# A change to a kernel

A Trainium2 kernel in Tile for eight cores. Each change is traced through the code before it is run; then its result is given, and at the end why.

## The inputs

From the reference program:

~~~python
kernel_name = 'mk_adj_preln_d2_adj_512_76e627'
~~~

The reference program's inputs, by name, type and shape, before any split over the cores:

~~~text
x: bfloat16 [4096, 512]
adj: bfloat16 [4096, 4096]
L0_gnn_W: bfloat16 [512, 512]
L1_gnn_weight: bfloat16 [512, 512]
L1_gnn_bias: bfloat16 [512]
L1_gnn_node_w: bfloat16 [512, 1]
L1_gnn_edge_w: bfloat16 [512, 512]
~~~

## The kernel

This version passes the check below.

~~~python
from concourse import bass, mybir, masks
AF = mybir.ActivationFunctionType
OP = mybir.AluOpType
AX = mybir.AxisListType
BF = mybir.dt.bfloat16
F32 = mybir.dt.float32
NB = 4
CLIP = 0.99999988079071044921875
ZMAX = 8.31776618957519531250
LNSET = "natural_log_exp_and_others"
def input_shard_spec():
    c = ("core_a", "core_b", "hbm")
    return {"x": (c, None), "adj": (c, None)}
def kernel(tc, ins, outs):
    nc = tc.nc
    x, adj, out = ins["x"], ins["adj"], outs[0]
    with (
        tc.sbuf_pool(name="st", bufs=1) as st,
        tc.sbuf_pool(name="wk", bufs=1) as wk,
        tc.sbuf_pool(name="ov", bufs=1) as ov,
        tc.psum_pool(name="ps", bufs=1) as ps,
        tc.tile_pool(name="dr", bufs=1, space=bass.MemoryType.DRAM) as dr,
    ):
        xs = st.tile([128, NB, 512], BF, name="xs")
        w0 = ov.tile([128, 4, 512], BF, name="w0", offset=20480)
        we = st.tile([128, 4, 512], BF, name="we")
        w1 = st.tile([128, 4, 512], BF, name="w1")
        nw = st.tile([128, 512], BF, name="nw")
        bi = st.tile([128, 512], BF, name="bi")
        ab = [st.tile([128, 8, NB, 128], BF, name="ab%d" % b) for b in range(NB)]
        idb = st.tile([128, 128], BF, name="idb")
        idf = st.tile([128, 128], F32, name="idf")
        onf = st.tile([128, 128], F32, name="onf")
        cst = st.tile([128, 2], F32, name="cst")
        heA = [st.tile([128, 8, 512], BF, name="heA%d" % b) for b in range(NB)]
        supA = [st.tile([128, 8, 514], BF, name="supA%d" % b) for b in range(NB)]
        x2 = [st.tile([128, 512], F32, name="x2_%d" % b) for b in range(NB)]
        heS = [st.tile([128, 512], BF, name="heS%d" % b) for b in range(NB)]
        supS = [st.tile([128, 514], BF, name="supS%d" % b) for b in range(NB)]
        at = [ov.tile([128, 32, 128], BF, name="at%d" % b, offset=b * 8192) for b in range(NB)]
        xA = [ov.tile([128, 8, 516], BF, name="xA%d" % k, offset=32768 + k * 8256) for k in range(NB)]
        oD = [dr.tile([1024, 512], BF, name="oD%d" % b) for b in range(NB)]
        nc.sync.dma_start(out=xs[:], in_=x.rearrange("(k p) d -> p k d", p=128))
        nc.sync.dma_start(out=w0[:], in_=ins["L0_gnn_W"].rearrange("(k p) d -> p k d", p=128))
        for b in range(NB):
            nc.sync.dma_start(out=ab[b][:].rearrange("p r k c -> p (r k c)"), in_=adj[b * 128:(b + 1) * 128, :])
        nc.sync.dma_start(out=we[:], in_=ins["L1_gnn_edge_w"].rearrange("(k p) d -> p k d", p=128))
        nc.sync.dma_start(out=w1[:], in_=ins["L1_gnn_weight"].rearrange("(k p) d -> p k d", p=128))
        nc.sync.dma_start(out=nw[:], in_=ins["L1_gnn_node_w"][:, :].rearrange("d o -> o d").broadcast_to([128, 512]))
        nc.sync.dma_start(out=bi[:], in_=ins["L1_gnn_bias"][:].unsqueeze(0).broadcast_to([128, 512]))
        masks.make_identity(nc, idb[:])
        masks.make_identity(nc, idf[:])
        nc.vector.memset(onf[:], 1.0)
        nc.vector.memset(cst[:, 0:1], 1e-5)
        nc.vector.memset(cst[:, 1:2], 1.0)
        eps, one = cst[:, 0:1], cst[:, 1:2]
        nc.scalar.preload_act_table_set(LNSET)
        def small(name, n=1, bufs=2):
            return wk.tile([128, n], F32, name=name, tag=name, bufs=bufs)
        def tr_ps(name):
            return ps.tile([128, 1024], BF, name=name, tag="tr", bufs=2)
        def acc_ps(name):
            return ps.tile([128, 512], F32, name=name, tag="acc", bufs=4)
        def mm_ps(name):
            return ps.tile([128, 512], F32, name=name, tag="mm", bufs=2)
        shared = [t[:] for t in (*xA, *heA, *supA, *oD)]
        with tc.collective(replica_groups=[list(range(8))], shared_outs=shared, sems=16) as cc:
            sx, sh, ss, so = (cc.sems[4 * i:4 * i + 4] for i in range(4))
            def gather(dst, src, sem, pat="R p f -> S p R f"):
                n = cc.remote_dma_broadcast_einops(dst, src, remote_sem=sem, repeat=pat)
                cc.wait_inc(sem, n, acquire=[dst])
            mv = small("mv", 2 * NB, 1)
            hh = small("hh", NB, 1)
            qq = small("qq", NB, 1)
            mxp = []
            for k in range(NB):
                s6 = small("s6", 6)
                nc.vector.bn_stats(s6[:], xs[:, k, :])
                nc.vector.bn_aggr(mv[:, 2 * k:2 * k + 2], s6[:])
                h = wk.tile([128, 512], BF, name="h", tag="h", bufs=2)
                nc.vector.tensor_scalar(h[:], xs[:, k, :], mv[:, 2 * k:2 * k + 1], 0.0, op0=OP.subtract, op1=OP.max)
                tp = tr_ps("tpx")
                for d in range(4):
                    nc.tensor.transpose(tp[:, d * 128:(d + 1) * 128], h[:, d * 128:(d + 1) * 128], idb[:])
                hT = wk.tile([128, 512], BF, name="hT", tag="hT", bufs=2)
                nc.vector.tensor_copy(hT[:], tp[:, 0:512])
                jk = wk.tile([128, 512], BF, name="jk", tag="jk", bufs=1)
                nc.vector.tensor_tensor_reduce(jk[:], h[:], h[:], 1.0, 0.0, OP.mult, OP.add, accum_out=hh[:, k:k + 1])
                mp = acc_ps("mxp")
                for d in range(4):
                    nc.tensor.matmul(mp[:], hT[:, d * 128:(d + 1) * 128], w0[:, d, :], start=d == 0, stop=d == 3)
                jk2 = wk.tile([128, 512], BF, name="jk2", tag="jk2", bufs=1)
                nc.scalar.activation(jk2[:], mp[:], AF.Square, accum_out=qq[:, k:k + 1])
                mxp.append(mp)
            vv = mv[:].rearrange("p (k t) -> p k t", t=2)[:, :, 1]
            lnv = small("lnv0", NB, 1)
            nc.scalar.activation(lnv[:], vv, AF.Ln, bias=eps)
            r2 = small("r2", NB, 1)
            nc.scalar.activation(r2[:], lnv[:], AF.Exp, scale=-1.0)
            rs = small("rs0", NB, 1)
            nc.scalar.activation(rs[:], lnv[:], AF.Exp, scale=-0.5)
            xn2 = small("xn2", NB, 1)
            nc.vector.tensor_mul(xn2[:], hh[:], r2[:])
            nc.vector.tensor_scalar_max(xn2[:], xn2[:], 1e-20)
            lx = small("lx", NB, 1)
            nc.scalar.activation(lx[:], xn2[:], AF.Ln)
            cx = small("cx", NB, 1)
            nc.scalar.activation(cx[:], lx[:], AF.Exp, scale=0.5)
            nc.vector.tensor_scalar_min(cx[:], cx[:], CLIP)
            l1 = small("l1", NB, 1)
            l2 = small("l2", NB, 1)
            nc.scalar.activation(l1[:], cx[:], AF.Ln, bias=one)
            nc.scalar.activation(l2[:], cx[:], AF.Ln, bias=one, scale=-1.0)
            ar = small("ar", NB, 1)
            nc.vector.tensor_sub(ar[:], l1[:], l2[:])
            mn2 = small("mn2", NB, 1)
            nc.vector.tensor_mul(mn2[:], qq[:], r2[:])
            nc.vector.tensor_scalar_max(mn2[:], mn2[:], 1e-20)
            lm = small("lm", NB, 1)
            nc.scalar.activation(lm[:], mn2[:], AF.Ln)
            rmn = small("rmn", NB, 1)
            nc.scalar.activation(rmn[:], lm[:], AF.Exp, scale=-0.5)
            rat = small("rat", NB, 1)
            nc.vector.tensor_sub(rat[:], lm[:], lx[:])
            nc.scalar.activation(rat[:], rat[:], AF.Exp, scale=0.5)
            yy = small("yy", NB, 1)
            nc.vector.scalar_tensor_tensor(yy[:], rat[:], 0.5, ar[:], op0=OP.mult, op1=OP.mult)
            th = small("th", NB, 1)
            nc.scalar.activation(th[:], yy[:], AF.Tanh)
            nc.vector.scalar_tensor_tensor(th[:], mn2[:], 1e-20, th[:], op0=OP.is_gt, op1=OP.mult)
            ga = small("ga", NB, 1)
            nc.vector.tensor_mul(ga[:], th[:], th[:])
            nc.vector.tensor_scalar(ga[:], ga[:], -0.5, 0.5, op0=OP.mult, op1=OP.add)
            nc.vector.reciprocal(ga[:], ga[:])
            nc.vector.tensor_scalar_max(ga[:], ga[:], 1e-15)
            gm = small("gm", NB, 1)
            nc.vector.tensor_scalar_add(gm[:], ga[:], -1.0)
            cf = small("cf", NB, 1)
            nc.vector.tensor_mul(cf[:], ga[:], th[:])
            nc.vector.tensor_mul(rmn[:], rmn[:], rs[:])
            nc.vector.tensor_mul(cf[:], cf[:], rmn[:])
            for k in range(NB):
                sx_k = ov.tile([128, 516], BF, name="xsend%d" % k, offset=24576 + k * 1056)
                nc.vector.tensor_scalar_mul(sx_k[:, 0:256], mxp[k][:, 0:256], cf[:, k:k + 1])
                nc.scalar.mul(sx_k[:, 260:516], mxp[k][:, 256:512], cf[:, k:k + 1])
                nc.vector.tensor_copy(sx_k[:, 256:257], gm[:, k:k + 1])
                nc.vector.tensor_sub(sx_k[:, 257:258], gm[:, k:k + 1], sx_k[:, 256:257])
                nc.vector.memset(sx_k[:, 258:260], 1.0)
                gather(xA[k][:], sx_k[:], sx[k])
            def trans(b):
                for k in range(NB):
                    tp = tr_ps("tpa")
                    for r in range(8):
                        nc.tensor.transpose(tp[:, r * 128:(r + 1) * 128], ab[b][:, r, k, :], idb[:])
                    dst = at[b][:, k * 8:(k + 1) * 8, :].rearrange("p r c -> p (r c)")
                    if k % 2:
                        nc.scalar.copy(dst, tp[:])
                    else:
                        nc.vector.tensor_copy(dst, tp[:])
            def aggr(bs):
                acc = {b: (acc_ps("accL"), acc_ps("accR")) for b in bs}
                for k in range(NB):
                    for b in bs:
                        for r in range(8):
                            lw = at[b][:, k * 8 + r, :]
                            s, e = k + r == 0, k * 8 + r == 31
                            nc.tensor.matmul(acc[b][0][:, 0:259], lw, xA[k][:, r, 0:259], start=s, stop=e)
                            nc.tensor.matmul(acc[b][1][:, 0:256], lw, xA[k][:, r, 260:516], start=s, stop=e)
                return acc
            nsc = [small("nsc%d" % b, 1, 1) for b in range(NB)]
            def mid(b, accs):
                aL, aR = accs
                nom = wk.tile([128, 512], F32, name="nom", tag="nom", bufs=2)
                da = small("da", 3)
                nc.vector.tensor_copy(da[:, 1:3], aL[:, 257:259])
                nc.vector.tensor_add(da[:, 0:1], aL[:, 256:257], da[:, 1:2])
                nc.vector.tensor_copy(nom[:, 0:256], aL[:, 0:256])
                nc.vector.tensor_copy(nom[:, 256:512], aR[:, 0:256])
                u = wk.tile([128, 512], F32, name="u", tag="u", bufs=1)
                n2 = small("n2")
                nc.scalar.activation(u[:], nom[:], AF.Square, accum_out=n2[:])
                pos = small("pos")
                rd = small("rd")
                t0 = small("t0")
                t1 = small("t1")
                nc.vector.tensor_scalar(pos[:], da[:, 0:1], 0.0, None, op0=OP.is_ge)
                nc.vector.tensor_scalar(pos[:], pos[:], 2.0, -1.0, op0=OP.mult, op1=OP.add)
                nc.vector.tensor_mul(t0[:], da[:, 0:1], pos[:])
                nc.vector.tensor_scalar_max(t0[:], t0[:], 1e-10)
                nc.vector.reciprocal(t0[:], t0[:])
                nc.vector.tensor_mul(rd[:], t0[:], pos[:])
                q2 = small("q2", 2)
                nc.vector.tensor_scalar(q2[:, 1:2], n2[:], rd[:], rd[:], op0=OP.mult, op1=OP.mult)
                nc.vector.tensor_scalar(q2[:, 0:1], q2[:, 1:2], -1.0, 1.0, op0=OP.mult, op1=OP.add)
                nc.vector.tensor_scalar_max(q2[:, 0:1], q2[:, 0:1], 1e-10)
                nc.vector.tensor_scalar_max(q2[:, 1:2], q2[:, 1:2], 1e-37)
                lq = small("lq", 2)
                nc.scalar.preload_act_table_set(LNSET)
                nc.scalar.activation(lq[:], q2[:], AF.Ln)
                sq = small("sq", 2)
                nc.scalar.activation(sq[:], lq[:], AF.Exp, scale=0.5)
                f = small("f")
                nc.vector.tensor_scalar_add(f[:], sq[:, 0:1], 1.0)
                nc.vector.reciprocal(f[:], f[:])
                na = small("na")
                nc.vector.tensor_scalar(na[:], f[:], sq[:, 1:2], 1e-10, op0=OP.mult, op1=OP.max)
                c = small("c")
                nc.vector.tensor_scalar_min(c[:], na[:], CLIP)
                la = small("la")
                lb = small("lb")
                nc.scalar.activation(la[:], c[:], AF.Ln, bias=one)
                nc.scalar.activation(lb[:], c[:], AF.Ln, bias=one, scale=-1.0)
                nc.vector.tensor_mul(t1[:], f[:], rd[:])
                nc.vector.reciprocal(na[:], na[:])
                nc.vector.tensor_mul(t1[:], t1[:], na[:])
                z = small("z")
                nc.vector.tensor_sub(z[:], la[:], lb[:])
                nc.vector.scalar_tensor_tensor(z[:], z[:], 0.5, da[:, 2:3], op0=OP.mult, op1=OP.mult)
                nc.vector.tensor_scalar(z[:], z[:], ZMAX, -ZMAX, op0=OP.min, op1=OP.max)
                kz = small("kz")
                nc.vector.tensor_mul(kz[:], z[:], t1[:])
                nc.scalar.activation(u[:], nom[:], AF.Relu, scale=kz[:])
                su = small("su")
                jk2 = wk.tile([128, 512], BF, name="jk2", tag="jk2", bufs=1)
                nc.scalar.activation(jk2[:], u[:], AF.Square, accum_out=su[:])
                nc.vector.tensor_scalar_max(su[:], su[:], 1e-20)
                lu = small("lu")
                nc.scalar.activation(lu[:], su[:], AF.Ln)
                un = small("un")
                nc.scalar.activation(un[:], lu[:], AF.Exp, scale=0.5)
                ru = small("ru")
                nc.scalar.activation(ru[:], lu[:], AF.Exp, scale=-0.5)
                tu = small("tu")
                nc.scalar.activation(tu[:], un[:], AF.Tanh)
                nc.scalar.preload_act_table_set(LNSET)
                nc.vector.tensor_mul(tu[:], tu[:], ru[:])
                nc.vector.scalar_tensor_tensor(x2[b][:], u[:], tu[:], xs[:, b, :], op0=OP.mult, op1=OP.add)
                s6 = small("s6", 6)
                nc.vector.bn_stats(s6[:], x2[b][:])
                m2 = small("m2", 2)
                nc.vector.bn_aggr(m2[:], s6[:])
                lv = small("lv")
                nc.scalar.activation(lv[:], m2[:, 1:2], AF.Ln, bias=eps)
                rsd = small("rsd")
                nc.scalar.activation(rsd[:], lv[:], AF.Exp, scale=-0.5)
                nmr = small("nmr")
                nc.vector.scalar_tensor_tensor(nmr[:], m2[:, 0:1], -1.0, rsd[:], op0=OP.mult, op1=OP.mult)
                h = wk.tile([128, 512], BF, name="h", tag="h", bufs=2)
                nc.scalar.activation(h[:], x2[b][:], AF.Relu, bias=nmr[:], scale=rsd[:])
                tp = tr_ps("tph")
                for d in range(4):
                    nc.tensor.transpose(tp[:, d * 128:(d + 1) * 128], h[:, d * 128:(d + 1) * 128], idb[:])
                hT = wk.tile([128, 512], BF, name="hT", tag="hT", bufs=2)
                nc.vector.tensor_copy(hT[:], tp[:, 0:512])
                hp = mm_ps("hp")
                for m in range(4):
                    for d in range(4):
                        nc.tensor.matmul(hp[:, m * 128:(m + 1) * 128], we[:, d, m * 128:(m + 1) * 128], hT[:, d * 128:(d + 1) * 128], start=d == 0, stop=d == 3)
                nc.scalar.copy(heS[b][:], hp[:])
                gather(heA[b][:], heS[b][:], sh[b])
                jk = wk.tile([128, 512], BF, name="jk", tag="jk", bufs=1)
                nc.vector.tensor_tensor_reduce(jk[:], h[:], nw[:], 1.0, 0.0, OP.mult, OP.add, accum_out=nsc[b][:])
                sp = mm_ps("sp")
                for d in range(4):
                    nc.tensor.matmul(sp[:], hT[:, d * 128:(d + 1) * 128], w1[:, d, :], start=d == 0, stop=d == 3)
                nc.vector.tensor_copy(supS[b][:, 0:512], sp[:])
                nc.vector.tensor_copy(supS[b][:, 512:513], nsc[b][:])
                nc.vector.tensor_sub(supS[b][:, 513:514], nsc[b][:], supS[b][:, 512:513])
                nc.gpsimd.tensor_tensor(x2[b][:], x2[b][:], bi[:], op=OP.add)
            trans(0)
            trans(1)
            acc = aggr([0, 1])
            mid(0, acc[0])
            mid(1, acc[1])
            trans(2)
            acc = aggr([2])
            mid(2, acc[2])
            trans(3)
            acc = aggr([3])
            mid(3, acc[3])
            for b in range(NB):
                gather(supA[b][:], supS[b][:], ss[b])
            es = [ov.tile([128, NB, 1024], F32, name="es%d" % b, offset=(b % 3) * 16384) for b in range(NB)]
            cm = [small("cm%d" % b, 8, 1) for b in range(NB)]
            def edge(b, k):
                mk = ov.tile([128, 8, 128], BF, name="mk", tag="mk", bufs=3, offset=49152)
                nc.vector.tensor_scalar(mk[:], ab[b][:, :, k, :], 0.0, -9e15, op0=OP.is_le, op1=OP.mult)
                for f in range(2):
                    ep = acc_ps("ep")
                    for m in range(4):
                        nc.tensor.matmul(ep[:], heS[b][:, m * 128:(m + 1) * 128], heA[k][:, 4 * f:4 * f + 4, m * 128:(m + 1) * 128], start=m == 0, stop=m == 3)
                    nc.vector.tensor_tensor_reduce(
                        es[b][:, k, f * 512:(f + 1) * 512], ep[:], mk[:, 4 * f:4 * f + 4, :].rearrange("p r c -> p (r c)"),
                        1.0, -3e38, OP.add, OP.max, accum_out=cm[b][:, 2 * k + f:2 * k + f + 1])
            def node():
                sa = small("sa", 32, 1)
                for k in range(NB):
                    nc.vector.tensor_add(sa[:, k * 8:(k + 1) * 8], supA[k][:, :, 512], supA[k][:, :, 513])
                m1 = small("m1", 1, 1)
                nc.vector.tensor_reduce(m1[:], sa[:], axis=AX.X, op=OP.max)
                tpm = mm_ps("tpm")
                nc.tensor.transpose(tpm[0:1, 0:128], m1[:], idf[:])
                g1 = small("g1", 1, 1)
                nc.vector.tensor_reduce(g1[0:1, :], tpm[0:1, 0:128], axis=AX.X, op=OP.max, negate=True)
                bp = mm_ps("bp")
                nc.tensor.matmul(bp[:, 0:1], onf[0:1, :], g1[0:1, :], start=True, stop=True)
                ng = small("ng", 1, 1)
                nc.vector.tensor_copy(ng[:], bp[:, 0:1])
                se = small("se", 1, 1)
                nc.scalar.activation(sa[:], sa[:], AF.Exp, bias=ng[:], accum_out=se[:])
                tb = mm_ps("tb")
                nc.tensor.matmul(tb[:, 0:1], onf[:], se[:], start=True, stop=True)
                rt = small("rt", 1, 1)
                nc.vector.reciprocal(rt[:], tb[:, 0:1])
                na = []
                for b in range(NB):
                    a = small("natt%d" % b, 1, 1)
                    nc.scalar.activation(a[:], nsc[b][:], AF.Exp, bias=ng[:])
                    nc.vector.tensor_mul(a[:], a[:], rt[:])
                    na.append(a)
                return na
            def soft(b):
                nm = small("nm")
                nc.vector.tensor_reduce(nm[:], cm[b][:], axis=AX.X, op=OP.max, negate=True)
                ds = small("ds", 4)
                pv = mm_ps("pv")
                for k in range(NB):
                    eb = ov.tile([128, 8, 128], BF, name="eb", tag="eb", bufs=2, offset=55296)
                    nc.scalar.activation(eb[:].rearrange("p r c -> p (r c)"), es[b][:, k, :], AF.Exp, bias=nm[:], accum_out=ds[:, k:k + 1])
                    nc.vector.tensor_mul(eb[:], eb[:], ab[b][:, :, k, :])
                    tp = tr_ps("tpp")
                    for r in range(8):
                        nc.tensor.transpose(tp[:, r * 128:(r + 1) * 128], eb[:, r, :], idb[:])
                    pt = ov.tile([128, 1024], BF, name="pt", tag="pt", bufs=3, offset=59392)
                    if k % 2:
                        nc.scalar.copy(pt[:], tp[:])
                    else:
                        nc.vector.tensor_copy(pt[:], tp[:])
                    for r in range(8):
                        nc.tensor.matmul(pv[:], pt[:, r * 128:(r + 1) * 128], supA[k][:, r, 0:512], start=k + r == 0, stop=k * 8 + r == 31)
                den = small("den")
                nc.vector.tensor_reduce(den[:], ds[:], axis=AX.X, op=OP.add)
                nc.vector.reciprocal(den[:], den[:])
                nc.vector.tensor_mul(den[:], den[:], natt[b][:])
                ob = wk.tile([128, 512], BF, name="ob", tag="h", bufs=2)
                nc.vector.scalar_tensor_tensor(ob[:], pv[:], den[:], x2[b][:], op0=OP.mult, op1=OP.add)
                gather(oD[b][:], ob[:], so[b], pat="R p f -> S (R p) f")
                nc.sync.dma_start(out=out.rearrange("(r k p) d -> k r p d", p=128, k=NB)[b], in_=oD[b][:].rearrange("(r p) d -> r p d", r=8))
            for b in range(3):
                for k in range(3):
                    edge(b, k)
            for b in range(3):
                edge(b, 3)
            natt = node()
            for k in range(NB):
                edge(3, k)
            for b in range(NB):
                soft(b)
~~~

## The check

Each version is built for the chip and then run in the instruction-level simulator with its race detector on. The run must end, and the outputs must be finite and agree with the reference within bounds. A version can fail by a data race, a semaphore race, a deadlock, NaN or inf, wrong values, a read of memory that it has not written, or a refusal by the build. The simulator fills memory that was never written with NaN and refuses most reads of bytes that still belong to an earlier tile. Tile gives a tile its slot at its first write; tiles of one tag take their slots in the order in which the code first writes them, while other ready work may be reordered; a deadlock over slots is found when the kernel is built. The race detector takes semaphore waits and drains, with what follows from them, as order. Queue order serves between TensorE's matmuls and transposes, except in the row-tile case below; on another engine it does not order a compute instruction's write after an earlier compute instruction's read, whatever the distance. It also counts as data races, when nothing orders them, two engines on one PSUM bank and 32-partition quadrant, reads included; two matmuls from different row tiles of one tiling mode into one bank and quadrant; and two Pool instructions in which different Q7 cores both read or both write the same 16 partitions, the cores being counted from each operand's start partition. A wait on an engine's compute instruction covers its earlier compute instructions. Most reads of SBUF or PSUM bytes last written under another tensor's name are refused, padding included.

## Change 1, to the kernel above

~~~diff
--- before.py
+++ after.py
@@ -23,8 +23,8 @@
     ):
         xs = st.tile([128, NB, 512], BF, name="xs")
         w0 = ov.tile([128, 4, 512], BF, name="w0", offset=20480)
-        we = st.tile([128, 4, 512], BF, name="we")
-        w1 = st.tile([128, 4, 512], BF, name="w1")
+        we = ov.tile([128, 4, 512], BF, name="we", offset=65792)
+        w1 = ov.tile([128, 4, 512], BF, name="w1", offset=69888)
         nw = st.tile([128, 512], BF, name="nw")
         bi = st.tile([128, 512], BF, name="bi")
         ab = [st.tile([128, 8, NB, 128], BF, name="ab%d" % b) for b in range(NB)]
@@ -40,7 +40,8 @@
         at = [ov.tile([128, 32, 128], BF, name="at%d" % b, offset=b * 8192) for b in range(NB)]
         xA = [ov.tile([128, 8, 516], BF, name="xA%d" % k, offset=32768 + k * 8256) for k in range(NB)]
         oD = [dr.tile([1024, 512], BF, name="oD%d" % b) for b in range(NB)]
-        nc.sync.dma_start(out=xs[:], in_=x.rearrange("(k p) d -> p k d", p=128))
+        for k in range(NB):
+            nc.sync.dma_start(out=xs[:, k, :], in_=x[k * 128:(k + 1) * 128, :])
         nc.sync.dma_start(out=w0[:], in_=ins["L0_gnn_W"].rearrange("(k p) d -> p k d", p=128))
         for b in range(NB):
             nc.sync.dma_start(out=ab[b][:].rearrange("p r k c -> p (r k c)"), in_=adj[b * 128:(b + 1) * 128, :])
@@ -64,15 +65,15 @@
         def mm_ps(name):
             return ps.tile([128, 512], F32, name=name, tag="mm", bufs=2)
         shared = [t[:] for t in (*xA, *heA, *supA, *oD)]
-        with tc.collective(replica_groups=[list(range(8))], shared_outs=shared, sems=16) as cc:
+        with tc.manual_schedule(engines={mybir.EngineType.PE}), tc.collective(replica_groups=[list(range(8))], shared_outs=shared, sems=16) as cc:
             sx, sh, ss, so = (cc.sems[4 * i:4 * i + 4] for i in range(4))
             def gather(dst, src, sem, pat="R p f -> S p R f"):
                 n = cc.remote_dma_broadcast_einops(dst, src, remote_sem=sem, repeat=pat)
                 cc.wait_inc(sem, n, acquire=[dst])
             mv = small("mv", 2 * NB, 1)
             hh = small("hh", NB, 1)
-            qq = small("qq", NB, 1)
             mxp = []
+            hs = []
             for k in range(NB):
                 s6 = small("s6", 6)
                 nc.vector.bn_stats(s6[:], xs[:, k, :])
@@ -84,69 +85,65 @@
                     nc.tensor.transpose(tp[:, d * 128:(d + 1) * 128], h[:, d * 128:(d + 1) * 128], idb[:])
                 hT = wk.tile([128, 512], BF, name="hT", tag="hT", bufs=2)
                 nc.vector.tensor_copy(hT[:], tp[:, 0:512])
-                jk = wk.tile([128, 512], BF, name="jk", tag="jk", bufs=1)
-                nc.vector.tensor_tensor_reduce(jk[:], h[:], h[:], 1.0, 0.0, OP.mult, OP.add, accum_out=hh[:, k:k + 1])
+                jk2 = wk.tile([128, 512], BF, name="jk2", tag="jk2", bufs=1)
+                nc.scalar.activation(jk2[:], h[:], AF.Square, accum_out=hh[:, k:k + 1])
                 mp = acc_ps("mxp")
                 for d in range(4):
                     nc.tensor.matmul(mp[:], hT[:, d * 128:(d + 1) * 128], w0[:, d, :], start=d == 0, stop=d == 3)
-                jk2 = wk.tile([128, 512], BF, name="jk2", tag="jk2", bufs=1)
-                nc.scalar.activation(jk2[:], mp[:], AF.Square, accum_out=qq[:, k:k + 1])
                 mxp.append(mp)
-            vv = mv[:].rearrange("p (k t) -> p k t", t=2)[:, :, 1]
-            lnv = small("lnv0", NB, 1)
-            nc.scalar.activation(lnv[:], vv, AF.Ln, bias=eps)
-            r2 = small("r2", NB, 1)
-            nc.scalar.activation(r2[:], lnv[:], AF.Exp, scale=-1.0)
-            rs = small("rs0", NB, 1)
-            nc.scalar.activation(rs[:], lnv[:], AF.Exp, scale=-0.5)
-            xn2 = small("xn2", NB, 1)
-            nc.vector.tensor_mul(xn2[:], hh[:], r2[:])
-            nc.vector.tensor_scalar_max(xn2[:], xn2[:], 1e-20)
-            lx = small("lx", NB, 1)
-            nc.scalar.activation(lx[:], xn2[:], AF.Ln)
-            cx = small("cx", NB, 1)
-            nc.scalar.activation(cx[:], lx[:], AF.Exp, scale=0.5)
-            nc.vector.tensor_scalar_min(cx[:], cx[:], CLIP)
-            l1 = small("l1", NB, 1)
-            l2 = small("l2", NB, 1)
-            nc.scalar.activation(l1[:], cx[:], AF.Ln, bias=one)
-            nc.scalar.activation(l2[:], cx[:], AF.Ln, bias=one, scale=-1.0)
-            ar = small("ar", NB, 1)
-            nc.vector.tensor_sub(ar[:], l1[:], l2[:])
-            mn2 = small("mn2", NB, 1)
-            nc.vector.tensor_mul(mn2[:], qq[:], r2[:])
-            nc.vector.tensor_scalar_max(mn2[:], mn2[:], 1e-20)
-            lm = small("lm", NB, 1)
-            nc.scalar.activation(lm[:], mn2[:], AF.Ln)
-            rmn = small("rmn", NB, 1)
-            nc.scalar.activation(rmn[:], lm[:], AF.Exp, scale=-0.5)
-            rat = small("rat", NB, 1)
-            nc.vector.tensor_sub(rat[:], lm[:], lx[:])
-            nc.scalar.activation(rat[:], rat[:], AF.Exp, scale=0.5)
-            yy = small("yy", NB, 1)
-            nc.vector.scalar_tensor_tensor(yy[:], rat[:], 0.5, ar[:], op0=OP.mult, op1=OP.mult)
-            th = small("th", NB, 1)
-            nc.scalar.activation(th[:], yy[:], AF.Tanh)
-            nc.vector.scalar_tensor_tensor(th[:], mn2[:], 1e-20, th[:], op0=OP.is_gt, op1=OP.mult)
-            ga = small("ga", NB, 1)
-            nc.vector.tensor_mul(ga[:], th[:], th[:])
-            nc.vector.tensor_scalar(ga[:], ga[:], -0.5, 0.5, op0=OP.mult, op1=OP.add)
-            nc.vector.reciprocal(ga[:], ga[:])
-            nc.vector.tensor_scalar_max(ga[:], ga[:], 1e-15)
-            gm = small("gm", NB, 1)
-            nc.vector.tensor_scalar_add(gm[:], ga[:], -1.0)
-            cf = small("cf", NB, 1)
-            nc.vector.tensor_mul(cf[:], ga[:], th[:])
-            nc.vector.tensor_mul(rmn[:], rmn[:], rs[:])
-            nc.vector.tensor_mul(cf[:], cf[:], rmn[:])
+            def piece(k):
+                lnv = small("lnv0")
+                nc.scalar.activation(lnv[:], mv[:, 2 * k + 1:2 * k + 2], AF.Ln, bias=eps)
+                r2 = small("r2")
+                nc.scalar.activation(r2[:], lnv[:], AF.Exp, scale=-1.0)
+                xn2 = small("xn2")
+                nc.vector.tensor_scalar(xn2[:], hh[:, k:k + 1], r2[:], 1e-20, op0=OP.mult, op1=OP.max)
+                lx = small("lx")
+                nc.scalar.activation(lx[:], xn2[:], AF.Ln)
+                cx = small("cx")
+                nc.scalar.activation(cx[:], lx[:], AF.Exp, scale=0.5)
+                nc.vector.tensor_scalar_min(cx[:], cx[:], CLIP)
+                l1 = small("l1")
+                l2 = small("l2")
+                nc.scalar.activation(l1[:], cx[:], AF.Ln, bias=one)
+                nc.scalar.activation(l2[:], cx[:], AF.Ln, bias=one, scale=-1.0)
+                ar = small("ar", 2)
+                nc.vector.tensor_sub(ar[:, 0:1], l1[:], l2[:])
+                nc.vector.tensor_sub(ar[:, 1:2], l2[:], l1[:])
+                hb = small("hb", 2)
+                nc.vector.tensor_scalar_mul(hb[:, 0:1], lx[:], -0.5)
+                nc.vector.tensor_scalar_mul(hb[:, 1:2], lnv[:], -0.5)
+                qq = small("qq")
+                jk = wk.tile([128, 512], BF, name="jk", tag="jk", bufs=1)
+                nc.scalar.activation(jk[:], mxp[k][:], AF.Square, accum_out=qq[:])
+                mn2 = small("mn2")
+                nc.vector.tensor_scalar(mn2[:], qq[:], r2[:], 1e-20, op0=OP.mult, op1=OP.max)
+                lm = small("lm")
+                nc.scalar.activation(lm[:], mn2[:], AF.Ln)
+                rat = small("rat")
+                nc.scalar.activation(rat[:], lm[:], AF.Exp, scale=0.5, bias=hb[:, 0:1])
+                ee = small("ee", 2)
+                nc.scalar.activation(ee[:, 0:1], rat[:], AF.Exp, scale=ar[:, 0:1])
+                nc.scalar.activation(ee[:, 1:2], rat[:], AF.Exp, scale=ar[:, 1:2])
+                rmn = small("rmn")
+                nc.scalar.activation(rmn[:], lm[:], AF.Exp, scale=-0.5, bias=hb[:, 1:2])
+                cf = small("cf")
+                nc.vector.tensor_scalar(cf[:], ee[:, 0:1], ee[:, 1:2], rmn[:], op0=OP.subtract, op1=OP.mult)
+                nz = small("nz")
+                nc.vector.tensor_scalar(nz[:], mn2[:], 1e-20, 0.5, op0=OP.is_gt, op1=OP.mult)
+                nc.vector.tensor_mul(cf[:], cf[:], nz[:])
+                sk = ov.tile([128, 516], BF, name="xsend%d" % k, offset=24576 + k * 1056)
+                nc.vector.tensor_scalar_mul(sk[:, 0:256], mxp[k][:, 0:256], cf[:])
+                nc.scalar.mul(sk[:, 260:516], mxp[k][:, 256:512], cf[:])
+                gm = small("gm")
+                nc.vector.tensor_add(gm[:], ee[:, 0:1], ee[:, 1:2])
+                nc.vector.tensor_scalar(gm[:], gm[:], 0.5, 1e-15 - 1.0, op0=OP.mult, op1=OP.max)
+                nc.vector.tensor_copy(sk[:, 256:257], gm[:])
+                nc.vector.tensor_sub(sk[:, 257:258], gm[:], sk[:, 256:257])
+                nc.vector.memset(sk[:, 258:260], 1.0)
+                gather(xA[k][:], sk[:], sx[k])
             for k in range(NB):
-                sx_k = ov.tile([128, 516], BF, name="xsend%d" % k, offset=24576 + k * 1056)
-                nc.vector.tensor_scalar_mul(sx_k[:, 0:256], mxp[k][:, 0:256], cf[:, k:k + 1])
-                nc.scalar.mul(sx_k[:, 260:516], mxp[k][:, 256:512], cf[:, k:k + 1])
-                nc.vector.tensor_copy(sx_k[:, 256:257], gm[:, k:k + 1])
-                nc.vector.tensor_sub(sx_k[:, 257:258], gm[:, k:k + 1], sx_k[:, 256:257])
-                nc.vector.memset(sx_k[:, 258:260], 1.0)
-                gather(xA[k][:], sx_k[:], sx[k])
+                piece(k)
             def trans(b):
                 for k in range(NB):
                     tp = tr_ps("tpa")
@@ -157,19 +154,20 @@
                         nc.scalar.copy(dst, tp[:])
                     else:
                         nc.vector.tensor_copy(dst, tp[:])
-            def aggr(bs):
-                acc = {b: (acc_ps("accL"), acc_ps("accR")) for b in bs}
-                for k in range(NB):
-                    for b in bs:
-                        for r in range(8):
-                            lw = at[b][:, k * 8 + r, :]
-                            s, e = k + r == 0, k * 8 + r == 31
-                            nc.tensor.matmul(acc[b][0][:, 0:259], lw, xA[k][:, r, 0:259], start=s, stop=e)
-                            nc.tensor.matmul(acc[b][1][:, 0:256], lw, xA[k][:, r, 260:516], start=s, stop=e)
-                return acc
+            accs = {}
+            def aggr(b, k):
+                if k == 0:
+                    accs[b] = (acc_ps("accL"), acc_ps("accR"))
+                aL, aR = accs[b]
+                for r in range(8):
+                    lw = at[b][:, k * 8 + r, :]
+                    s, e = k + r == 0, k * 8 + r == 31
+                    nc.tensor.matmul(aL[:, 0:259], lw, xA[k][:, r, 0:259], start=s, stop=e)
+                    nc.tensor.matmul(aR[:, 0:256], lw, xA[k][:, r, 260:516], start=s, stop=e)
             nsc = [small("nsc%d" % b, 1, 1) for b in range(NB)]
-            def mid(b, accs):
-                aL, aR = accs
+            hts = {}
+            def mida(b):
+                aL, aR = accs[b]
                 nom = wk.tile([128, 512], F32, name="nom", tag="nom", bufs=2)
                 da = small("da", 3)
                 nc.vector.tensor_copy(da[:, 1:3], aL[:, 257:259])
@@ -183,19 +181,20 @@
                 rd = small("rd")
                 t0 = small("t0")
                 t1 = small("t1")
-                nc.vector.tensor_scalar(pos[:], da[:, 0:1], 0.0, None, op0=OP.is_ge)
-                nc.vector.tensor_scalar(pos[:], pos[:], 2.0, -1.0, op0=OP.mult, op1=OP.add)
-                nc.vector.tensor_mul(t0[:], da[:, 0:1], pos[:])
-                nc.vector.tensor_scalar_max(t0[:], t0[:], 1e-10)
+                nc.vector.tensor_scalar(pos[:], da[:, 0:1], 0.0, 2.0, op0=OP.is_ge, op1=OP.mult)
+                nc.vector.tensor_scalar_add(pos[:], pos[:], -1.0)
+                nc.vector.tensor_scalar(t0[:], da[:, 0:1], pos[:], 1e-10, op0=OP.mult, op1=OP.max)
                 nc.vector.reciprocal(t0[:], t0[:])
                 nc.vector.tensor_mul(rd[:], t0[:], pos[:])
+                ha = small("ha")
+                nc.vector.tensor_scalar_mul(ha[:], da[:, 2:3], 0.5)
                 q2 = small("q2", 2)
-                nc.vector.tensor_scalar(q2[:, 1:2], n2[:], rd[:], rd[:], op0=OP.mult, op1=OP.mult)
-                nc.vector.tensor_scalar(q2[:, 0:1], q2[:, 1:2], -1.0, 1.0, op0=OP.mult, op1=OP.add)
+                sqr = small("sqr")
+                nc.vector.tensor_scalar(sqr[:], n2[:], rd[:], rd[:], op0=OP.mult, op1=OP.mult)
+                nc.vector.tensor_scalar(q2[:, 0:1], sqr[:], -1.0, 1.0, op0=OP.mult, op1=OP.add)
                 nc.vector.tensor_scalar_max(q2[:, 0:1], q2[:, 0:1], 1e-10)
-                nc.vector.tensor_scalar_max(q2[:, 1:2], q2[:, 1:2], 1e-37)
+                nc.vector.tensor_scalar_max(q2[:, 1:2], sqr[:], 1e-37)
                 lq = small("lq", 2)
-                nc.scalar.preload_act_table_set(LNSET)
                 nc.scalar.activation(lq[:], q2[:], AF.Ln)
                 sq = small("sq", 2)
                 nc.scalar.activation(sq[:], lq[:], AF.Exp, scale=0.5)
@@ -210,12 +209,10 @@
                 lb = small("lb")
                 nc.scalar.activation(la[:], c[:], AF.Ln, bias=one)
                 nc.scalar.activation(lb[:], c[:], AF.Ln, bias=one, scale=-1.0)
-                nc.vector.tensor_mul(t1[:], f[:], rd[:])
                 nc.vector.reciprocal(na[:], na[:])
-                nc.vector.tensor_mul(t1[:], t1[:], na[:])
+                nc.vector.tensor_scalar(t1[:], f[:], rd[:], na[:], op0=OP.mult, op1=OP.mult)
                 z = small("z")
-                nc.vector.tensor_sub(z[:], la[:], lb[:])
-                nc.vector.scalar_tensor_tensor(z[:], z[:], 0.5, da[:, 2:3], op0=OP.mult, op1=OP.mult)
+                nc.vector.tensor_scalar(z[:], la[:], lb[:], ha[:], op0=OP.subtract, op1=OP.mult)
                 nc.vector.tensor_scalar(z[:], z[:], ZMAX, -ZMAX, op0=OP.min, op1=OP.max)
                 kz = small("kz")
                 nc.vector.tensor_mul(kz[:], z[:], t1[:])
@@ -228,12 +225,17 @@
                 nc.scalar.activation(lu[:], su[:], AF.Ln)
                 un = small("un")
                 nc.scalar.activation(un[:], lu[:], AF.Exp, scale=0.5)
+                ev = small("ev")
+                nc.scalar.activation(ev[:], un[:], AF.Exp, scale=-2.0)
                 ru = small("ru")
                 nc.scalar.activation(ru[:], lu[:], AF.Exp, scale=-0.5)
+                ep = small("epl")
+                nc.vector.tensor_scalar_add(ep[:], ev[:], 1.0)
+                nc.vector.reciprocal(ep[:], ep[:])
+                em = small("emi")
+                nc.vector.tensor_scalar(em[:], ev[:], -1.0, 1.0, op0=OP.mult, op1=OP.add)
                 tu = small("tu")
-                nc.scalar.activation(tu[:], un[:], AF.Tanh)
-                nc.scalar.preload_act_table_set(LNSET)
-                nc.vector.tensor_mul(tu[:], tu[:], ru[:])
+                nc.vector.tensor_scalar(tu[:], em[:], ep[:], ru[:], op0=OP.mult, op1=OP.mult)
                 nc.vector.scalar_tensor_tensor(x2[b][:], u[:], tu[:], xs[:, b, :], op0=OP.mult, op1=OP.add)
                 s6 = small("s6", 6)
                 nc.vector.bn_stats(s6[:], x2[b][:])
@@ -247,11 +249,16 @@
                 nc.vector.scalar_tensor_tensor(nmr[:], m2[:, 0:1], -1.0, rsd[:], op0=OP.mult, op1=OP.mult)
                 h = wk.tile([128, 512], BF, name="h", tag="h", bufs=2)
                 nc.scalar.activation(h[:], x2[b][:], AF.Relu, bias=nmr[:], scale=rsd[:])
-                tp = tr_ps("tph")
+                nc.gpsimd.tensor_tensor(x2[b][:], x2[b][:], bi[:], op=OP.add)
+                hs.append(h)
+            def midb(b):
+                h = hs[b]
+                tp = ps.tile([128, 1024], BF, name="tph", tag="mm", bufs=2)
                 for d in range(4):
                     nc.tensor.transpose(tp[:, d * 128:(d + 1) * 128], h[:, d * 128:(d + 1) * 128], idb[:])
                 hT = wk.tile([128, 512], BF, name="hT", tag="hT", bufs=2)
                 nc.vector.tensor_copy(hT[:], tp[:, 0:512])
+                hts[b] = hT
                 hp = mm_ps("hp")
                 for m in range(4):
                     for d in range(4):
@@ -260,29 +267,21 @@
                 gather(heA[b][:], heS[b][:], sh[b])
                 jk = wk.tile([128, 512], BF, name="jk", tag="jk", bufs=1)
                 nc.vector.tensor_tensor_reduce(jk[:], h[:], nw[:], 1.0, 0.0, OP.mult, OP.add, accum_out=nsc[b][:])
+            def midc(b):
+                hT = hts[b]
                 sp = mm_ps("sp")
                 for d in range(4):
                     nc.tensor.matmul(sp[:], hT[:, d * 128:(d + 1) * 128], w1[:, d, :], start=d == 0, stop=d == 3)
                 nc.vector.tensor_copy(supS[b][:, 0:512], sp[:])
                 nc.vector.tensor_copy(supS[b][:, 512:513], nsc[b][:])
                 nc.vector.tensor_sub(supS[b][:, 513:514], nsc[b][:], supS[b][:, 512:513])
-                nc.gpsimd.tensor_tensor(x2[b][:], x2[b][:], bi[:], op=OP.add)
-            trans(0)
-            trans(1)
-            acc = aggr([0, 1])
-            mid(0, acc[0])
-            mid(1, acc[1])
-            trans(2)
-            acc = aggr([2])
-            mid(2, acc[2])
-            trans(3)
-            acc = aggr([3])
-            mid(3, acc[3])
-            for b in range(NB):
-                gather(supA[b][:], supS[b][:], ss[b])
-            es = [ov.tile([128, NB, 1024], F32, name="es%d" % b, offset=(b % 3) * 16384) for b in range(NB)]
+                if b == NB - 1:
+                    for i in range(NB):
+                        gather(supA[i][:], supS[i][:], ss[i])
+            es = {}
             cm = [small("cm%d" % b, 8, 1) for b in range(NB)]
             def edge(b, k):
+                es[b, k] = ov.tile([128, 1024], F32, name="es%d_%d" % (b, k), offset=(b % 3) * 16384 + k * 4096)
                 mk = ov.tile([128, 8, 128], BF, name="mk", tag="mk", bufs=3, offset=49152)
                 nc.vector.tensor_scalar(mk[:], ab[b][:, :, k, :], 0.0, -9e15, op0=OP.is_le, op1=OP.mult)
                 for f in range(2):
@@ -290,7 +289,7 @@
                     for m in range(4):
                         nc.tensor.matmul(ep[:], heS[b][:, m * 128:(m + 1) * 128], heA[k][:, 4 * f:4 * f + 4, m * 128:(m + 1) * 128], start=m == 0, stop=m == 3)
                     nc.vector.tensor_tensor_reduce(
-                        es[b][:, k, f * 512:(f + 1) * 512], ep[:], mk[:, 4 * f:4 * f + 4, :].rearrange("p r c -> p (r c)"),
+                        es[b, k][:, f * 512:(f + 1) * 512], ep[:], mk[:, 4 * f:4 * f + 4, :].rearrange("p r c -> p (r c)"),
                         1.0, -3e38, OP.add, OP.max, accum_out=cm[b][:, 2 * k + f:2 * k + f + 1])
             def node():
                 sa = small("sa", 32, 1)
@@ -319,40 +318,89 @@
                     nc.vector.tensor_mul(a[:], a[:], rt[:])
                     na.append(a)
                 return na
-            def soft(b):
-                nm = small("nm")
-                nc.vector.tensor_reduce(nm[:], cm[b][:], axis=AX.X, op=OP.max, negate=True)
-                ds = small("ds", 4)
-                pv = mm_ps("pv")
-                for k in range(NB):
-                    eb = ov.tile([128, 8, 128], BF, name="eb", tag="eb", bufs=2, offset=55296)
-                    nc.scalar.activation(eb[:].rearrange("p r c -> p (r c)"), es[b][:, k, :], AF.Exp, bias=nm[:], accum_out=ds[:, k:k + 1])
-                    nc.vector.tensor_mul(eb[:], eb[:], ab[b][:, :, k, :])
-                    tp = tr_ps("tpp")
-                    for r in range(8):
-                        nc.tensor.transpose(tp[:, r * 128:(r + 1) * 128], eb[:, r, :], idb[:])
-                    pt = ov.tile([128, 1024], BF, name="pt", tag="pt", bufs=3, offset=59392)
-                    if k % 2:
-                        nc.scalar.copy(pt[:], tp[:])
-                    else:
-                        nc.vector.tensor_copy(pt[:], tp[:])
-                    for r in range(8):
-                        nc.tensor.matmul(pv[:], pt[:, r * 128:(r + 1) * 128], supA[k][:, r, 0:512], start=k + r == 0, stop=k * 8 + r == 31)
+            pvs = {}
+            dss = {}
+            nms = {}
+            pts = {}
+            def softa(b, k):
+                if k == 0:
+                    nms[b] = small("nm")
+                    nc.vector.tensor_reduce(nms[b][:], cm[b][:], axis=AX.X, op=OP.max, negate=True)
+                    dss[b] = small("ds", 4)
+                eb = ov.tile([128, 8, 128], BF, name="eb", tag="eb", bufs=4, offset=55296)
+                nc.scalar.activation(eb[:].rearrange("p r c -> p (r c)"), es[b, k][:], AF.Exp, bias=nms[b][:], accum_out=dss[b][:, k:k + 1])
+                nc.vector.tensor_mul(eb[:], eb[:], ab[b][:, :, k, :])
+                tp = tr_ps("tpp")
+                for r in range(8):
+                    nc.tensor.transpose(tp[:, r * 128:(r + 1) * 128], eb[:, r, :], idb[:])
+                pt = ov.tile([128, 1024], BF, name="pt", tag="pt", bufs=3, offset=65792)
+                if k % 2:
+                    nc.scalar.copy(pt[:], tp[:])
+                else:
+                    nc.vector.tensor_copy(pt[:], tp[:])
+                pts[b, k] = pt
+            def softb(b, k):
+                if k == 0:
+                    pvs[b] = mm_ps("pv")
+                pv, pt = pvs[b], pts[b, k]
+                for r in range(8):
+                    nc.tensor.matmul(pv[:], pt[:, r * 128:(r + 1) * 128], supA[k][:, r, 0:512], start=k + r == 0, stop=k * 8 + r == 31)
+                if k < NB - 1:
+                    return
                 den = small("den")
-                nc.vector.tensor_reduce(den[:], ds[:], axis=AX.X, op=OP.add)
+                nc.vector.tensor_reduce(den[:], dss[b][:], axis=AX.X, op=OP.add)
                 nc.vector.reciprocal(den[:], den[:])
                 nc.vector.tensor_mul(den[:], den[:], natt[b][:])
                 ob = wk.tile([128, 512], BF, name="ob", tag="h", bufs=2)
                 nc.vector.scalar_tensor_tensor(ob[:], pv[:], den[:], x2[b][:], op0=OP.mult, op1=OP.add)
-                gather(oD[b][:], ob[:], so[b], pat="R p f -> S (R p) f")
-                nc.sync.dma_start(out=out.rearrange("(r k p) d -> k r p d", p=128, k=NB)[b], in_=oD[b][:].rearrange("(r p) d -> r p d", r=8))
+                obs.append(ob)
+            steps = [(b, k) for b in range(NB) for k in range(NB)]
+            obs = []
+            trans(0)
+            trans(1)
+            aggr(0, 0)
+            aggr(1, 0)
+            trans(2)
+            aggr(0, 1)
+            aggr(1, 1)
+            trans(3)
+            for k in (2, 3):
+                aggr(0, k)
+                aggr(1, k)
+            mida(0)
+            for k in range(NB):
+                aggr(2, k)
+            mida(1)
+            aggr(3, 0)
+            midb(0)
+            mida(2)
+            for k in range(1, NB):
+                aggr(3, k)
+            midb(1)
+            mida(3)
+            midc(0)
+            midc(1)
+            edge(0, 0)
+            edge(1, 0)
+            midb(2)
+            midc(2)
+            edge(2, 0)
             for b in range(3):
-                for k in range(3):
+                edge(b, 1)
+            midb(3)
+            midc(3)
+            for k in (2, 3):
+                for b in range(3):
                     edge(b, k)
-            for b in range(3):
-                edge(b, 3)
             natt = node()
             for k in range(NB):
                 edge(3, k)
-            for b in range(NB):
-                soft(b)
+            softa(0, 0)
+            for n in range(16):
+                if n < 15:
+                    softa(*steps[n + 1])
+                softb(*steps[n])
+                if n % 4 == 3:
+                    b = n // 4
+                    gather(oD[b][:], obs[b][:], so[b], pat="R p f -> S (R p) f")
+                    nc.sync.dma_start(out=out.rearrange("(r k p) d -> k r p d", p=128, k=NB)[b], in_=oD[b][:].rearrange("(r p) d -> r p d", r=8))
~~~

### Trace

1. The hunks in order.
 - `we` and `w1` move from `st` to `ov` at offsets 65792 and 69888.
 - `xs` is loaded by four DMAs.
 - `tc.manual_schedule(engines={PE})` wraps the body; `qq` is dropped from the setup and `hs` added.
 - `hh` is now an ACT Square into `jk2`. The batched [128,4] scalar chain becomes `piece(k)`, with Exp in place of Tanh.
 - `aggr` is split per (b,k). `mid` becomes `mida`, `midb` and `midc`. Tanh and its table preloads go. `tph` moves from tag `tr` to `mm`.
 - `es` becomes 16 tiles of 4096 bytes. `eb` gets bufs=4, `pt` moves to 65792, and `soft` becomes `softa` and `softb`.
 - The driver order is rewritten.

2. Map of `ov` in bytes per partition.
 - `at0..3`: 0 to 32768 in steps of 8192. `w0`: 20480–24576. `xsend`: 24576–28776.
 - `xA0..3`: 32768, 41024, 49280 and 57536, ending at 65792. `we`: 65792–69888. `w1`: 69888–73984.
 - `es[b,k]`: (b%3)·16384 + k·4096, so 0–49152. `mk`: 49152–55296. `eb`: 4·2048 from 55296, to 63488. `pt`: 3·2048 from 65792, to 71936.
 - `ov` grows by 8192 and `st` shrinks by 8192. The new small tiles are a few bytes of data each. Space closes.

3. Does `pt` destroy weights still needed? `we` is last read in `midb(3)` and `w1` in `midc(3)`. Both precede every `softa` in PE order, and Tile releases a tile only after all its accessors. `pt` is written in full from `tp` before softb reads it. Closed.

4. `xs[:, k, :]` takes rows k·128..k·128+127, the same layout as "(k p) d -> p k d". Closed.

5. Algebra of `piece`. Before: y = rat·0.5·ar, th = tanh y, ga = 2/(1−th²) = 2cosh²y. So gm = ga−1 = cosh 2y, and ga·th = 2·sinh y·cosh y = sinh 2y.
 - After: `ee` holds exp(±rat·ar) = exp(±2y). `cf` = (e⁺−e⁻)·rmn·nz, where nz = 0.5 when mn2 > 1e-20, and `gm` = 0.5·(sum).
 - `hb[:,0:1]` = −lx/2 gives rat = sqrt(mn2/xn2). `hb[:,1:2]` = −lnv/2 folds in the old `rs`.
 - At mn2 = 1e-20, rat is tiny and gm ≈ 1, against the old 1/0.5−1 = 1.
 - `ar` is at most ln(2/1.2e-7) ≈ 16.6, so exp is finite for moderate rat. The old 1−th² cancels near th = 1 and the new form does not, so the values do not get worse there.

6. Algebra of `mida`. tanh(un) = (1−e^{−2un})/(1+e^{−2un}): `em`·`ep`·`ru` is tanh(un)/un. At the floor un = 1e-10 it gives 0, harmless since u is about 0 there.
 - `pos` is is_ge·2 then −1. `t0` = max(da·pos, 1e-10). `z` = (la−lb)·ha with ha = 0.5·da2. `t1` = f·rd·na, after na's reciprocal and after `c` read the old na. All match the removed lines.

7. Operand legality. Two pointer scalars appear in the `cf`, `z`, `t1` and `tu` lines; all are F32, as the Trainium skill's VectorE page requires. Exp with a [P,1] scale and [P,1] bias is an ordinary ACTIVATE. `jk` reads PSUM `mxp` on ACT and writes bf16 to SBUF. The Pool add touches only SBUF. `tph` is 1024·2 = 2048 bytes, one bank. Closed.

8. Is the ACT table set right with the preloads gone? Ln and Exp share natural_log_exp_and_others, and Square, Relu and Copy are the cheap filler functions. Tanh no longer occurs. The initial `preload_act_table_set(LNSET)` stays.

9. PSUM count: tr 2 + acc 4 + mm 2 = 8 banks. With PE in code order, does `acc` cycle?
 - `mxp0..3` fill four slots. `aggr(0,0)` needs mxp0 and mxp1 freed, `aggr(1,0)` mxp2 and mxp3. `piece` frees them and issues no PE work.
 - `aggr(2,0)` needs acc0, freed by `mida(0)`, whose accumulation ended at `aggr(0,3)` earlier in PE order. `aggr(3,0)` needs acc1, freed by `mida(1)`; it has no PE work.
 - `edge(0,0)` needs acc2, read at the start of `mida(2)`. Closed.

10. Do tags `h` and `hT` cycle?
 - Order of `h` after the first loop: mida 0, 1, 2, 3, then ob. `h2` needs `midb(0)` done; it stands before `mida(2)` and its PE work precedes aggr(3,1). `h3` needs `midb(1)`, placed before `mida(3)`.
 - `hs.append` happens in mida order, so hs[b] is b's.
 - `hT2` needs `midc(0)` and `hT3` needs `midc(1)`; both come before `midb(2)`.
 - `mm`: tph0, hp0, tph1, hp1, sp0, sp1, tph2, and so on. Each is freed by one DVE or ACT copy. No cycle.

11. `trans(3)` writes `at3` over the `xsend` bytes. Their release needs all four sends, which need only `piece`. `at2` over `w0` waits for the first-loop matmuls, earlier on PE. `aggr(0,1)` needs `xA[1]` from all cores; each sends without waiting on `trans`. Closed.

12. Edges against old data. `es[1,0]` at 16384 needs at2 released (`aggr(2,3)`). `es[1,2]` at 24576 needs at3. `es[2,2]` at 40960 overlaps xA0 and xA1. `mk` overlaps xA1 and xA2. The last reader of all these is `aggr(3,k)`, ahead of the first edge in PE order. edge(b,k) reads heA[k] gathered in `midb(k)`, and `midb(2)` and `midb(3)` stand before edge(2,0) and edge(b,2..3). Edge(1,0) uses heS[1] from `midb(1)`. Closed.

13. The sharpest question: `es[3,k]` shares bytes with `es[0,k]`, but `edge(3,k)` comes before `softa(0,k)` in code, and PE may no longer reorder. Does this deadlock?
 - edge(3,0) and edge(3,1) fill four `ep` banks. Edge(3,2) on PE waits for a reduce that writes `es[3,0]`, which waits for es[0,0]'s release.
 - The only reader of `es[0,0]` is the Exp of softa(0,0) on ACT. It needs `nm` from `cm[0]`, finished at edge(0,3), and an `eb` slot. No PE instruction.
 - The same holds for k = 1, 2, 3: Exps 0..3 use eb slots 0..3, all free with bufs=4. With two slots, Exp(0,2) would wait for transposes that sit behind edge(3,3) on PE, a cycle. Four slots cut it.
 - `mk` has 3 slots; mk(3,3) waits for edge(3,0)'s reduces. Only PE is held to code order, so the Exps may go ahead of the blocked reduces. Closed.

14. `node` stalls PE until `supA` arrives. The four gathers are issued in `midc(3)`, already past on every core's PE, so no core waits on a core behind its own `node`. It uses `mm` slots tpm, bp, tb, each freed by a DVE read.

15. Soft loop. n=0: softa(0,0), softa(0,1), softb(0,0). n=3: softa(1,0), then softb(0,3) ends pv0, obs[0], gather. softa(1,0) takes eb slot 0, freed by (0,0)'s transposes. n=8: pv2 needs pv0, freed by the ob0 line. n=15: only softb(3,3). At most two `pt` are live of three. `ob2` waits for ob0's send. Closed.

16. `x2 += bi` now follows the Relu that reads x2, still after bn_stats; its next reader is the `ob` line. Tile orders ACT read, Pool write and DVE read.

17. Unwritten bytes: `sk` columns 0–255, 256, 257, 258–259 and 260–515 are all written. Both halves of each `es` precede its Exp. `tph` is read only in its written 512 columns.

18. Semaphores: still one per gather, sx, sh, ss and so indexed 0..3, each used once. The inner workings of `manual_schedule` and `wait_inc` are not printed.

19. Weighing. No fault was found. The riskiest new access is the write of `es[3,k]` over `es[0,k]` under fixed PE order. It is closed by `tag="eb", bufs=4` with per-k `es` tiles. The remaining risk is the unseen builder behaviour and numerical bounds. The forecast is a pass.

Verdict before the run: it passes the check (chance of passing: 80 in 100).

### Result

The version passed the check.

## Why change 1 passed

A near version deadlocked:

~~~text
concourse.bass_interp.DeadlockException: Deadlock detected!
Tile eb_1683 (needed by I-1684, InstActivation from kernel.py::330) is waiting for a slot of tag 'eb' (without tag= or offset=, a tile's tag is its name) of pool 'ov' (bufs=2); all of that tag's slots are held by eb_1646, eb_1660.
Tile mk_1629 (needed by I-1630, InstTensorScalarPtr from kernel.py::285) is waiting for a slot of tag 'mk' (without tag= or offset=, a tile's tag is its name) of pool 'ov' (bufs=3); all of that tag's slots are held by mk_1587, mk_1601, mk_1615.
[cut]
~~~

From that version to this one (the hunks that bear on the fault; one other is left out):

~~~diff
--- before.py
+++ after.py
@@ -279,7 +279,8 @@
                     for i in range(NB):
                         gather(supA[i][:], supS[i][:], ss[i])
-            es = [ov.tile([128, NB, 1024], F32, name="es%d" % b, offset=(b % 3) * 16384) for b in range(NB)]
+            es = {}
             cm = [small("cm%d" % b, 8, 1) for b in range(NB)]
             def edge(b, k):
+                es[b, k] = ov.tile([128, 1024], F32, name="es%d_%d" % (b, k), offset=(b % 3) * 16384 + k * 4096)
                 mk = ov.tile([128, 8, 128], BF, name="mk", tag="mk", bufs=3, offset=49152)
                 nc.vector.tensor_scalar(mk[:], ab[b][:, :, k, :], 0.0, -9e15, op0=OP.is_le, op1=OP.mult)
@@ -289,5 +290,5 @@
                         nc.tensor.matmul(ep[:], heS[b][:, m * 128:(m + 1) * 128], heA[k][:, 4 * f:4 * f + 4, m * 128:(m + 1) * 128], start=m == 0, stop=m == 3)
                     nc.vector.tensor_tensor_reduce(
-                        es[b][:, k, f * 512:(f + 1) * 512], ep[:], mk[:, 4 * f:4 * f + 4, :].rearrange("p r c -> p (r c)"),
+                        es[b, k][:, f * 512:(f + 1) * 512], ep[:], mk[:, 4 * f:4 * f + 4, :].rearrange("p r c -> p (r c)"),
                         1.0, -3e38, OP.add, OP.max, accum_out=cm[b][:, 2 * k + f:2 * k + f + 1])
             def node():
@@ -327,11 +328,11 @@
                     nc.vector.tensor_reduce(nms[b][:], cm[b][:], axis=AX.X, op=OP.max, negate=True)
                     dss[b] = small("ds", 4)
-                eb = ov.tile([128, 8, 128], BF, name="eb", tag="eb", bufs=2, offset=55296)
-                nc.scalar.activation(eb[:].rearrange("p r c -> p (r c)"), es[b][:, k, :], AF.Exp, bias=nms[b][:], accum_out=dss[b][:, k:k + 1])
+                eb = ov.tile([128, 8, 128], BF, name="eb", tag="eb", bufs=4, offset=55296)
+                nc.scalar.activation(eb[:].rearrange("p r c -> p (r c)"), es[b, k][:], AF.Exp, bias=nms[b][:], accum_out=dss[b][:, k:k + 1])
                 nc.vector.tensor_mul(eb[:], eb[:], ab[b][:, :, k, :])
                 tp = tr_ps("tpp")
                 for r in range(8):
                     nc.tensor.transpose(tp[:, r * 128:(r + 1) * 128], eb[:, r, :], idb[:])
-                pt = ov.tile([128, 1024], BF, name="pt", tag="pt", bufs=3, offset=59392)
+                pt = ov.tile([128, 1024], BF, name="pt", tag="pt", bufs=3, offset=65792)
                 if k % 2:
                     nc.scalar.copy(pt[:], tp[:])
~~~

The place most likely to break is `edge(3, k)`. `manual_schedule(engines={mybir.EngineType.PE})` holds TensorE to code order, and all four `edge(3, k)` precede `softa(0, 0)`, while b=3 reuses the bytes of b=0 (`(b % 3) * 16384`).

In the near version `es3` is one tile, so its first write needs all four Exps of b=0 done. With `bufs=2`, the third Exp waits for transposes queued on TensorE behind `edge(3, 2)`. Its matmuls wait for an `acc` bank, which needs a reduce that writes `es3`. The message fits: `eb_1683` waits on `eb_1646` and `eb_1660`, and `mk_1629`, likely that of `edge(3, 3)`, waits on three held slots.

Here `es[b, k]` releases one k at a time and `bufs=4` lets all four Exps run with no TensorE work. Traced by hand, either alone seems enough (not run): with per-k tiles, Exps 0 and 1 free `es[0, 0]` and `es[0, 1]`, and the last four `ep` tiles then fit the four banks.

The kernel before the change had whole `es` tiles and `bufs=2` too; its TensorE work was not held to code order. The code prints the call to `manual_schedule`, not what it does: that it holds TensorE to code order is read from its argument and agrees with the slot waits in the message.

On a chip. No chip run of this version is shown, and a pass in the simulator leaves that open.

The trace in hindsight. The forecast was right. Step 13 decided it: it named the reuse, the fixed TensorE order and the four `eb` slots. One remark there is false: with two slots, "a cycle". Given the printed per-k `es` tiles, Exps 0 and 1 free `es[0, 0]` and `es[0, 1]`, `edge(3, 2)` and `edge(3, 3)` get their banks, and the transposes follow (not run). The cycle needs whole `es` tiles as well. Step 7 overstates a rule: two pointer scalars of one VectorE instruction must share a dtype, not be F32; these share F32, so its conclusion stands. Step 18 leaves `manual_schedule` unprinted; step 13 assumes it binds only TensorE, from the argument `engines={mybir.EngineType.PE}`. The pass settles, for the simulator, the doubts about builder behaviour and numerical bounds.

To carry over. When one engine is pinned to code order, trace each tile whose bytes are reused before its readers appear in that order, and check that those readers can finish with the slots they have and no later work of the pinned engine.
